# A change to a kernel

A Trainium2 kernel in raw Bass. Each change is traced through the code before it is run; then its result is given, and at the end why.

## The inputs

From the reference program:

~~~python
kernel_name = 'mk_cond_seq_d2_seqx_r4_1e7ce3'
~~~

The reference program's inputs, by name, type and shape:

~~~text
x: float32 [8, 256, 256]
cond_1024: float32 [8, 256]
mask_BxSxSx11_ik0: int32 [8, 256, 256, 11]
L0_cond_W_self: float32 [256, 512]
L0_cond_b_self: float32 [256]
L0_cond_w_bias: float32 [11]
L0_cond_b_bias: float32 []
L0_cond_Wq: float32 [2, 256, 256]
L0_cond_bq: float32 [2, 256]
L0_cond_Wk: float32 [2, 256, 256]
L0_cond_bk: float32 [2, 256]
L0_cond_Wout: float32 [2, 16, 16, 256]
L0_cond_bout: float32 [2, 256]
L1_cond_Wm: float32 [256, 1536]
L1_cond_bm: float32 [1536]
L1_cond_Lam_re: float32 [64]
L1_cond_Lam_im: float32 [64]
L1_cond_B_re: float32 [64, 256]
L1_cond_B_im: float32 [64, 256]
L1_cond_C_re: float32 [256, 64]
L1_cond_C_im: float32 [256, 64]
L1_cond_D_diag: float32 [256]
L1_cond_log_step: float32 [64]
L1_cond_Wc: float32 [256, 512]
L1_cond_bc: float32 [512]
L1_cond_W1: float32 [256, 1024]
L1_cond_b1: float32 [1024]
L1_cond_W2: float32 [1024, 256]
L1_cond_b2: float32 [256]
~~~

## The kernel

This version passes the check below. Parts that the changes do not touch are left out, as marked.

~~~python
from contextlib import ExitStack
import numpy as np
import concourse.bass as bass
from concourse import mybir
F32 = mybir.dt.float32
F32R = mybir.dt.float32r
I32 = mybir.dt.int32
ALU = mybir.AluOpType
ACT = mybir.ActivationFunctionType
AX_X = mybir.AxisListType.X
P = 128
B = 8
N = 256
F = 256
KT = F // P
NT = N // P
D = 2
H = 16
G = F // H
M = 20
L = 11
HM = H * M
HB = P // G
CH = 6
CR = CH * M
CHUNK_HEAD = (0, 6, 10)
CHUNK_COLS = ((0, 96), (96, 192), (192, 256))
NC = len(CHUNK_HEAD)
KV = B * M
GB = 4
GR = GB * M
S = 64
FF = 4 * F
FT = FF // P
NEG = -9000000000000000.0
EPS = 1e-5
ROUND = 12582912.0
TWO_PI = 6.283185307179586
# ... lines 39 to 44 left out
SIN_SCALE = 6.2831845
C_ID = 0
C_KMASK = C_ID + P
C_BSEL = C_KMASK + HB
C_KVSEL = C_BSEL + B
C_TIME = C_KVSEL + KV
C_SIGN = C_TIME + N
C_ROW = C_SIGN + 1
C_ONE = C_ROW + P
C_BIASROW = C_ONE + GR
C_LATE = C_BIASROW + 1
C_REP = C_LATE
C_VMASK = C_REP + D * HM
C_GSEL = C_VMASK + F
C_END = C_GSEL + GB * CR
# ... lines 60 to 90 left out
def build(nc, dram):
    ctx = ExitStack()
    with ctx:
        def sb(name, shape, dt=F32):
            return ctx.enter_context(nc.sbuf_tensor(name, shape, dt))
        def sem(name):
            return ctx.enter_context(nc.semaphore(name))
        def f32(ap):
            return ap.bitcast(F32)
        const = sb("const", [P, C_END])
# ... lines 101 to 106 left out
        wk, wq, wout = (stage[:, k].rearrange("p (k n) -> p k n", k=KT) for k in range(3))
# ... lines 108 to 110 left out
        w2 = stage[:, 2:4].rearrange("p a (b n) -> p (a b) n", n=F)
# ... lines 112 to 114 left out
        wk_h, wk_l, wout_h, wout_l = (g[:, k * FT // 2:(k + 1) * FT // 2].rearrange("p (k a) n -> p k (a n)", k=KT)
                                      for g in (gl_h, gl_l) for k in range(2))
        w1_h, w1_l = sb("w1_h", [P, KT, FF], F32R), sb("w1_l", [P, KT, FF], F32R)
        w2_h, w2_l = sb("w2_h", [P, FT, F], F32R), sb("w2_l", [P, FT, F], F32R)
        NMOD = 8 * KT
# ... lines 120 to 125 left out
        rows = sb("rows", [1, F + D * F])
# ... lines 127 to 136 left out
        skv_h, skv_l = sb("skv_h", [P, KT, KV], F32R), sb("skv_l", [P, KT, KV], F32R)
# ... lines 138 to 147 left out
        bwT = sb("bwT", [P, KT, 2, P])
        cri = sb("cri", [P, 2, F])
        cw = sb("cw", [P, 2, F])
        rot = sb("rot", [P, 2, N])
# ... lines 152 to 200 left out
        tb = [v[:, k] for v in (res, y2_kept, uT) for k in range(2)]
        ps = ctx.enter_context(nc.psum_tensor("ps", [P, 8, 512], F32))
        ROWS, FEAT, SCORE, PROB, B6, B7 = 0, 1, 2, 4, 6, 7
        VO = PROB, B7
        def bank(n, *dims):
            size = int(np.prod(dims))
            return ps[:, n, 0:size] if len(dims) == 1 else ps[:, n, 0:size].rearrange(
                "p (a b) -> p a b", a=dims[0])
        s_const, s_wselfq, s_rows, s_small, s_lam, s_bri, s_cri, s_wmod = (sem(n) for n in (
            "const_loaded", "wselfq_loaded", "rows_loaded", "small_loaded", "lam_loaded", "b_loaded",
            "c_loaded", "wmod_loaded"))
# ... lines 212 to 214 left out
        high = sem("high_parts")
        low, low_mlp = sem("low_parts"), sem("low_parts_mlp")
        at = {n: k + 1 for k, n in enumerate(split_order)}
# ... lines 218 to 220 left out
        cleared, consts_r, cond_ready, qw_ready, kv_sums, nzkv_ready = (sem(n) for n in (
            "cleared", "consts_rounded", "cond_part_ready", "qw_ready", "kv_sums", "nzkv_ready"))
        skv_ready, skv_hs, skv_ls, kh_ready, kh_copied = (sem(n) for n in (
            "skv_ready", "skv_h_ready", "skv_l_ready", "kh_ready", "kh_copied"))
        vo_ready, vo_hs, vo_ls, vo_spread, vo_copied = (sem(n) for n in (
            "vo_ready", "vo_h_ready", "vo_l_ready", "vo_spread", "vo_copied"))
        mod_ready, mod_copied, params_step = sem("mod_ready"), sem("mod_copied"), sem("params_ready")
        s5_step, turns, rot_ready, bw_ready, cw_ready, bwt_ready, bwt_copied = (sem(n) for n in (
            "s5_step", "turns_ready", "rot_ready", "bw_ready", "cw_ready", "bwt_ready", "bwt_copied"))
# ... lines 230 to 257 left out
        GIVEN = 1
        def waited(eng, signal, value):
            if not (isinstance(value, int) and value <= 0):
                eng.wait_ge(signal, value)
        def stepper(eng, chain):
            count = {}
            def step(ins, signal=chain):
                count[signal.name] = count.get(signal.name, 0) + 1
                ins.then_inc(signal, 1)
                eng.wait_ge(signal, count[signal.name])
            return step
        def all_turns(eng, turn):
            turn(2, 1, 0, None)
            with eng.Fori(0, B - 3) as i:
                turn(i + 3, i + 2, i + 1, i)
            turn(None, B - 1, B - 2, B - 3)
            turn(None, None, B - 1, B - 2)
            turn(None, None, None, B - 1)
        @block.sync
        def _(sp):
            def load_xT(u):
                waited(sp, x_low, u)
                sp.dma_start(xT[:], dram["xT"][bass.ds(u, 1)].rearrange("b p k n -> (b p) k n")).then_inc(s_xT, 16)
            def load_adj(u):
                waited(sp, counted, u)
                waited(sp, label_floats, u)
                sp.dma_start(adj[:], dram["adj"][bass.ds(u, 1)].rearrange("b p t l -> (b p) t l")).then_inc(s_adj, 16)
            def load_x(u):
                waited(sp, y_ready, u)
                sp.dma_start(x[:], dram["x"][bass.ds(u, 1)].rearrange("b (t p) f -> p (b t) f", p=P)).then_inc(s_x, 16)
            def store(u):
                sp.wait_ge(res_ready, GIVEN + u + 1)
                sp.dma_start(dram["out"][bass.ds(u, 1)].rearrange("b (t p) f -> p (b t) f", p=P), res[:]).then_inc(s_out, 16)
            for signal, count in ((ff_copied, KT), (ff_ready, KT), (res_ready, 1), (s_out, 16)):
                sp.sem_inc(signal, GIVEN * count)
            sp.dma_start(lam[:], dram["lam"]).then_inc(s_lam, 16)
            sp.dma_start(wself[:], dram["wself"]).then_inc(loaded["wself"], 16)
            sp.dma_start(xkv[:], dram["xkv"]).then_inc(loaded["xkv"], 16)
            load_xT(0)
            sp.dma_start(const[:, 0:C_LATE], dram["const"][:, 0:C_LATE]).then_inc(s_const, 16)
            for name in ("wk", "wq"):
                sp.dma_start(parts[name][0][:], dram[name]).then_inc(loaded[name], 16)
            load_adj(0)
            sp.dma_start(wout[:], dram["wout"]).then_inc(loaded["wout"], 16)
            sp.dma_start(const[:, C_LATE:C_END], dram["const"][:, C_LATE:C_END]).then_inc(s_const_late, 16)
            sp.dma_start(wmod[:], dram["wmod"]).then_inc(s_wmod, 16)
            load_x(0)
            for name, before in (("w1", "wq"), ("w2", "wout")):
                sp.wait_ge(low, at[before])
                if name == "w2":
                    sp.wait_ge(cond_ready, 1)
                sp.dma_start(parts[name][0][:], dram[name]).then_inc(loaded[name], 16)
            load_xT(1)
            load_adj(1)
            for u in (1, 2):
                load_xT(u + 1)
                load_adj(u + 1)
                load_x(u)
            with sp.Fori(0, B - 4) as i:
                load_xT(i + 4)
                load_adj(i + 4)
                load_x(i + 3)
                store(i)
            load_x(B - 1)
            for u in range(B - 4, B):
                store(u)
            sp.wait_ge(s_out, 16 * (GIVEN + B))
        @block.gpsimd
        def _(pool):
# ... lines 327 to 341 left out
            def x_parts(u):
                pool.wait_ge(x_high, u + 1)
                pool.tensor_tensor(x_l[:], xT[:], f32(x_h[:]), ALU.subtract).then_inc(x_low, 1)
            def label_weights(u):
                pool.wait_ge(label_floats, u + 1)
                pool.tensor_tensor(weighed[:], weighed[:], wbias[:].unsqueeze(1).broadcast_to([P, NT * D * M, L]),
                                   ALU.mult).then_inc(label_weighed, 1)
            def key_blocks(u):
                waited(pool, scored, NT * u)
                keys = kh[:, :, bass.ds(u * M, M)]
                pool.tensor_tensor(kbd[:], keys.unsqueeze(2).broadcast_to([P, D * KT, HB, M]),
                                   const[:, C_KMASK:C_KMASK + HB].unsqueeze(1).unsqueeze(3)
                                   .broadcast_to([P, D * KT, HB, M]), ALU.mult).then_inc(kbd_ready, 1)
            def value_blocks(u):
                waited(pool, attended, u)
                pool.tensor_tensor(vbd[0:CR, :, :], vo_all[0:CR, bass.ds(u, 1), :]
                                   .rearrange("p b (d f) -> p (b d) f", d=D),
                                   const[0:CR, C_VMASK:C_VMASK + F].unsqueeze(1).broadcast_to([CR, D, F]),
                                   ALU.mult).then_inc(vbd_ready, 1)
            def probabilities(u, t):
                pool.wait_ge(inverted, NT * u + t + 1)
                pool.tensor_tensor(soft[:, t], soft[:, t], srec[:, t].unsqueeze(2).broadcast_to([P, D * H, M]),
                                   ALU.mult).then_inc(probs_ready, 1)
            def rstd_of(u, k):
                pool.wait_ge(mv_s[k], NT * u + NT)
                pool.tensor_tensor(veps[:, k], mv[:, k, :, 1], eps[:], ALU.add).then_inc(veps_s[k], 1)
                pool.wait_ge(veps_s[k], u + 1)
                pool.tensor_tensor(rstd[:, k], veps[:, k], half[:], ALU.pow).then_inc(rstd_s[k], 1)
                pool.wait_ge(rstd_s[k], u + 1)
                pool.tensor_tensor(mrs[:, k], mv[:, k, :, 0], rstd[:, k], ALU.mult).then_inc(mrs_s[k], 1)
            def take_s5_params(u):
                waited(pool, a_ready, KT * u)
                pool.tensor_copy(cur_a[:], par_a[:, bass.ds(u, 1), :].rearrange("p b k -> p (b k)")).then_inc(cur_a_s, 1)
            def take_mlp_params(u):
                waited(pool, m_ready, KT * u)
                pool.tensor_copy(cur_f[:], par_f[:, bass.ds(u, 1), 0:4].rearrange("p b k -> p (b k)")).then_inc(cur_f_s, 1)
            def take_gate(u):
                pool.wait_ge(ff_copied, KT * (GIVEN + u))
                pool.tensor_copy(cur_g[:], par_f[:, bass.ds(u, 1), 4:8].rearrange("p b k -> p (b k)")).then_inc(cur_g_s, 1)
            def skip_term(u):
                pool.wait_ge(u_ready, KT * u + KT)
                pool.tensor_tensor(gdu[:], uT[:], cur_a[:, 6:6 + KT].unsqueeze(2).broadcast_to([P, KT, N]), ALU.mult)\
                    .then_inc(gdu_ready, 1)
            def mlp_low_part(name):
                whole, part_h, part_l = parts[name]
                pool.wait_ge(high, at[name])
                pool.tensor_tensor(part_l[:], whole[:], f32(part_h[:]), ALU.subtract).then_inc(low_mlp, 1)
            def turn(un, ua, ub, uc):
# ... lines 390 to 431 left out
            step(pool.tensor_tensor(fl, r, fh, ALU.subtract), turn_parts)
            pool.wait_ge(kh_copied, D * KT)
            pool.wait_ge(s_const, 16)
            key_blocks(0)
            pool.wait_ge(s_small, 16 * 2)
            label_weights(0)
            pool.wait_ge(vo_copied, 1)
            pool.wait_ge(s_const_late, 16)
            value_blocks(0)
            probabilities(0, 0)
            probabilities(0, 1)
            pool.wait_ge(rot_ready, 2)
            cs, sn = rot[:, 0, 1:2], rot[:, 1, 1:2]
            nr, ni, den, e, c2 = v(20), v(21), v(22), v(25), v(28)
# ... lines 446 to 466 left out
            x_parts(1)
            pool.wait_ge(vo_copied, B)
            pool.wait_ge(params_step, 11)
            all_turns(pool, turn)
        @block.scalar
        def _(act):
            def tokens_high(u):
                act.wait_ge(s_xT, 16 * u + 16)
                waited(act, feat_ready, u)
                act.activation(x_h[:], xT[:], ACT.Copy).then_inc(x_high, 1)
            def label_float(u):
                act.wait_ge(s_adj, 16 * u + 16)
                waited(act, label_sums, u)
                act.activation(weighed[:], adj[:], ACT.Copy).then_inc(label_floats, 1)
            def features_high(u):
                act.wait_ge(feat_ready, u + 1)
                act.activation(sf_h[:], bank(FEAT, KT, N), ACT.Copy).then_inc(feat_h, 1)
            def queries(u, d):
                act.wait_ge(q_ready, D * u + d + 1)
                for k in range(KT):
                    act.activation(qT[:, d, k], bank(ROWS + d, KT, N)[:, k], ACT.Identity,
                                   bias=bq[:, d * KT + k:d * KT + k + 1]).then_inc(q_copied, 1)
            def additive(u):
                act.wait_ge(addt_ready, u + 1)
                act.activation(addT[:], bank(PROB + 1, NT, P), ACT.Copy).then_inc(addt_copied, 1)
            def exponentials(u, t):
                act.wait_ge(shifted_s, NT * u + t + 1)
                act.activation(soft[:, t], soft[:, t], ACT.Exp).then_inc(exped, 1)
            def transposed(u, t):
                act.wait_ge(pt_ready, NT * u + t + 1)
                act.activation(pT[0:CR, t], ps[0:CR, PROB:PROB + D, 0:NC * P], ACT.Copy).then_inc(pt_copied, 1)
            def s5_input(u):
                act.wait_ge(lnt_ready[0], u + 1)
                act.wait_ge(cur_a_s, u + 1)
                for k in range(KT):
                    act.activation(uT[:, k], bank(B6, KT, N)[:, k], ACT.Identity, bias=cur_a[:, 2 + k:3 + k],
                                   scale=cur_a[:, k:k + 1]).then_inc(u_ready, 1)
            def mlp_input(u):
                act.wait_ge(lnt_ready[1], u + 1)
                act.wait_ge(cur_f_s, u + 1)
                waited(act, m_ls, u)
                for k in range(KT):
                    act.activation(mt[:, k], bank(B6, KT, N)[:, k], ACT.Identity, bias=cur_f[:, 2 + k:3 + k],
                                   scale=cur_f[:, k:k + 1]).then_inc(m_ready, 1)
            def gelus(u, q):
                if q == 0:
                    act.wait_ge(ff_ready, KT * (GIVEN + u))
                act.wait_ge(h_ready, FT // 2 * u + q + 1)
                for k in (2 * q, 2 * q + 1):
                    act.activation(gl[:, k], bank((PROB, B7)[q % 2], 2, N)[:, k % 2], ACT.Gelu_apprx_tanh,
                                   bias=b12[:, k:k + 1]).then_inc(gelu_s, 1)
                act.wait_ge(gelu_s, FT * u + 2 * q + 2)
                act.activation(gl_h[:, 2 * q:2 * q + 2], gl[:, 2 * q:2 * q + 2], ACT.Copy).then_inc(gl_hs, 1)
            def mlp_output(u):
                act.wait_ge(cur_g_s, u + 1)
                for k in range(KT):
                    act.wait_ge(ff_ready, KT * (GIVEN + u) + k + 1)
                    act.activation(ffT[:, k], ps[:, SCORE + k, 0:N], ACT.Identity, bias=cur_g[:, 2 + k:3 + k],
                                   scale=cur_g[:, k:k + 1]).then_inc(ff_copied, 1)
            def keep_y2(u):
                act.wait_ge(y2_ready, u + 1)
                act.wait_ge(res_ready, GIVEN + u)
                act.activation(y2_kept[:], y2[:], ACT.Copy).then_inc(y2_copied, 1)
            def turn(un, ua, ub, uc):
                if uc is not None:
                    gelus(uc, 0)
                if ua is not None:
                    features_high(ua)
                if ub is not None:
                    s5_input(ub)
                if uc is not None:
                    gelus(uc, 1)
                    keep_y2(uc)
                if ua is not None:
                    queries(ua, 0)
                    queries(ua, 1)
                    additive(ua)
                if uc is not None:
                    gelus(uc, 2)
                    gelus(uc, 3)
                if ua is not None:
                    exponentials(ua, 0)
                if un is not None:
                    label_float(un)
                    tokens_high(un)
                if ua is not None:
                    exponentials(ua, 1)
                    transposed(ua, 0)
                    transposed(ua, 1)
                if ub is not None:
                    mlp_input(ub)
                if uc is not None:
                    mlp_output(uc)
            def high_part(name):
                whole, part_h, _ = parts[name]
                act.wait_ge(loaded[name], 16)
                act.activation(part_h[:], whole[:], ACT.Copy).then_inc(high, 1)
            def copy_values(b):
                act.wait_ge(vo_spread, b + 1)
                act.activation(vo_all[0:CR, b], ps[0:CR, (B7, B6)[b % 2], :], ACT.Copy).then_inc(vo_copied, 1)
            act.dma_start(wselfq[:], dram["wselfq"]).then_inc(s_wselfq, 16)
            act.dma_start(condT[:], dram["condT"]).then_inc(s_cond, 16)
            act.dma_start(rows[:], dram["rows"]).then_inc(s_rows, 16)
            act.dma_start(small[:], dram["small"]).then_inc(s_small, 16)
            act.dma_start(lbias[:], dram["lbias"].broadcast_to([P, L + 1])).then_inc(s_small, 16)
            high_part("wself")
            high_part("xkv")
            tokens_high(0)
            high_part("wk")
            act.dma_start(bri[:], dram["b_ri"]).then_inc(s_bri, 16)
            act.dma_start(cri[:], dram["c_ri"]).then_inc(s_cri, 16)
            act.wait_ge(skv_ready, 1)
            act.activation(skv_h[:], bank(SCORE, KT, KV), ACT.Copy).then_inc(skv_hs, 1)
            high_part("wq")
            features_high(0)
            act.wait_ge(s_small, 16 * 2)
            for d in range(D):
                act.wait_ge(kh_ready, d + 1)
                for k in range(KT):
                    act.activation(kh[:, d * KT + k], bank(SCORE + 1 + d, KT, KV)[:, k], ACT.Identity,
                                   bias=bk[:, d * KT + k:d * KT + k + 1]).then_inc(kh_copied, 1)
            label_float(0)
            high_part("wout")
            queries(0, 0)
            queries(0, 1)
            for g in range(B // GB):
                act.wait_ge(vo_ready, g + 1)
                act.activation(vo_h[0:GR, g], ps[0:GR, VO[g], :], ACT.Copy).then_inc(vo_hs, 1)
            additive(0)
            act.wait_ge(turns, 2)
            for k in range(2):
                act.activation(rot[:, k], tb[4 + k], ACT.Sin, scale=SIN_SCALE).then_inc(rot_ready, 1)
            copy_values(0)
            exponentials(0, 0)
            exponentials(0, 1)
            high_part("w1")
            copy_values(1)
            transposed(0, 0)
            copy_values(2)
            transposed(0, 1)
            copy_values(3)
            tokens_high(1)
            label_float(1)
            for b in range(4, B):
                copy_values(b)
            high_part("w2")
            act.wait_ge(bwt_ready, 1)
            act.activation(bwT[:].rearrange("p k s q -> p (k s q)"), ps[:, 7, :], ACT.Copy).then_inc(bwt_copied, 1)
            all_turns(act, turn)
        @block.tensor
        def _(pe):
            def three(out, wh, wl, xh, xl, first, last):
                pe.matmul(out, wh, xh, start=first, stop=False, skip_group_check=True)
                pe.matmul(out, wh, xl, start=False, stop=False, skip_group_check=True)
                return pe.matmul(out, wl, xh, start=False, stop=last, skip_group_check=True)
            def rowsums(u):
                pe.wait_ge(x_high, u + 1)
                pe.wait_ge(x_low, u + 1)
                waited(pe, q_copied, D * KT * u)
                for k in range(KT):
                    for part in (x_h, x_l):
                        last = pe.matmul(bank(ROWS, N), ones_r[:], part[:, k], start=k == 0 and part is x_h,
                                         stop=k == KT - 1 and part is x_l)
                last.then_inc(row_sums, 1)
            def features(u):
                waited(pe, y_ready, u)
                for f in range(KT):
                    for k in range(KT):
                        cols = slice(f * P, (f + 1) * P)
                        three(bank(FEAT, KT, N)[:, f], wself_h[:, k, cols], wself_l[:, k, cols], x_h[:, k], x_l[:, k],
                              f == 0 and k == 0, False)
                pe.wait_ge(nz_ready, u + 1)
                for f in range(KT):
                    last = pe.matmul(bank(FEAT, KT, N)[:, f], qw[:, f * P:(f + 1) * P], nz[:], start=False,
                                     stop=f == KT - 1, skip_group_check=True)
                last.then_inc(feat_ready, 1)
            def queries(u, d):
                if d == 0:
                    pe.wait_ge(feat_h, u + 1)
                    pe.wait_ge(feat_l, u + 1)
                for f in range(KT):
                    cols = slice(d * F + f * P, d * F + (f + 1) * P)
                    for k in range(KT):
                        last = three(bank(ROWS + d, KT, N)[:, f], wq_h[:, k, cols], wq_l[:, k, cols],
                                     sf_h[:, k], sf_l[:, k], k == 0, k == KT - 1)
                last.then_inc(q_ready, 1)
            def additive(u):
                pe.wait_ge(add_ready, 2 * u + 2)
                waited(pe, pt_copied, NT * u)
                for t in range(NT):
                    last = pe.transpose(bank(PROB + 1, NT, P)[:, t], addn[:, t].rearrange("p d m -> p (d m)"), ident)
                last.then_inc(addt_ready, 1)
            def scores(u, t):
                if t == 0:
                    pe.wait_ge(kbd_ready, u + 1)
                    pe.wait_ge(q_copied, D * KT * (u + 1))
                    pe.wait_ge(addt_copied, u + 1)
                rows_t = slice(t * P, (t + 1) * P)
                for d in range(D):
                    out = ps[:, (SCORE, ROWS)[t] + d, 0:HM]
                    pe.matmul(out, addT[:, t], rep_r[:, d], start=True, stop=False, skip_group_check=True)
                    for k in range(KT):
                        last = pe.matmul(out[:, k * HB * M:(k + 1) * HB * M], qT[:, d, k, rows_t],
                                         kbd[:, d * KT + k].rearrange("p h m -> p (h m)"), start=False,
                                         stop=k == KT - 1, skip_group_check=True)
                last.then_inc(scored, 1)
            def prob_transposes(u, t):
                pe.wait_ge(probs_ready, NT * u + t + 1)
                waited(pe, pt_copied, NT * u + t)
                if t == 0:
                    waited(pe, gelu_s, FT * (u - 1) - 2)
                for d in range(D):
                    rows_of = soft[:, t, d * H:(d + 1) * H].rearrange("p h m -> p (h m)")
                    for c, h in enumerate(CHUNK_HEAD):
                        last = pe.transpose(ps[0:CR, PROB + d, c * P:(c + 1) * P],
                                            rows_of[:, h * M:h * M + CR], ident)
                last.then_inc(pt_ready, 1)
            def own_features(u):
                pe.wait_ge(shifted_s, NT * u + NT)
                for t in range(NT):
                    rows_t = slice(t * P, (t + 1) * P)
                    for k in range(KT):
                        out = ps[:, FEAT, t * F + k * P:t * F + (k + 1) * P]
                        pe.matmul(out, sf_h[:, k, rows_t], ident_r[:], start=t == 0 and k == 0, stop=False,
                                  skip_group_check=True)
                        pe.matmul(out, sf_l[:, k, rows_t], ident_r[:], start=False, stop=False,
                                  skip_group_check=True)
            def attend(u, t):
                if t == 0:
                    pe.wait_ge(vbd_ready, u + 1)
                pe.wait_ge(pt_copied, NT * u + t + 1)
                for d in range(D):
                    for c, (lo, hi) in enumerate(CHUNK_COLS):
                        last = pe.matmul(ps[:, FEAT, t * F + lo:t * F + hi], pT[0:CR, t, d, c * P:(c + 1) * P],
                                         vbd[0:CR, d, lo:hi], start=False,
                                         stop=t == NT - 1 and d == D - 1 and c == NC - 1, skip_group_check=True)
                if t == NT - 1:
                    last.then_inc(attended, 1)
            def ln_transposes(u, n):
                pe.wait_ge(ln_s[n], NT * u + NT)
                if n == 0:
                    waited(pe, m_ready, KT * u)
                for t in range(NT):
                    for k in range(KT):
                        last = pe.transpose(bank(B6, KT, N)[:, k, t * P:(t + 1) * P],
                                            ln[:, n, t, k * P:(k + 1) * P], ident)
                last.then_inc(lnt_ready[n], 1)
            def s5_in(u):
                pe.wait_ge(u_ready, KT * u + KT)
                for s in range(2):
                    for k in range(KT):
                        last = pe.matmul(bank(B6, 2, N)[:, s], bwT[:, k, s], uT[:, k], start=k == 0,
                                         stop=k == KT - 1)
                last.then_inc(bu_ready, 1)
            def s5_out(u):
                pe.wait_ge(cz_s, u + 1)
                for f in range(KT):
                    for s in range(2):
                        last = pe.matmul(bank(B6, KT, N)[:, f], cw[:, s, f * P:(f + 1) * P], cz[:, s],
                                         start=s == 0, stop=s == 1)
                last.then_inc(c_ready, 1)
            def s5_transposes(u):
                pe.wait_ge(a_ready, KT * (u + 1))
                for t in range(NT):
                    for k in range(KT):
                        last = pe.transpose(bank(B6, NT, F)[:, t, k * P:(k + 1) * P],
                                            aT[:, k, t * P:(t + 1) * P], ident)
                last.then_inc(at_ready, 1)
# ... lines 735 to 748 left out
            def mlp_down(u, q, ua):
                if q == 0 and ua is not None:
                    pe.wait_ge(shifted_s, NT * ua + 1)
                pe.wait_ge(gl_hs, FT // 2 * u + q + 1)
                pe.wait_ge(gl_ls, FT // 2 * u + q + 1)
                for f in range(KT):
                    cols = slice(f * P, (f + 1) * P)
                    for k in (2 * q, 2 * q + 1):
                        last = three(ps[:, SCORE + f, 0:N], w2_h[:, k, cols], w2_l[:, k, cols], gl_h[:, k],
                                     gl_l[:, k], k == 0, k == FT - 1)
                    if q == FT // 2 - 1:
                        last.then_inc(ff_ready, 1)
            def mlp_transposes(u):
                for k in range(KT):
                    pe.wait_ge(ff_copied, KT * (GIVEN + u) + k + 1)
                    for t in range(NT):
                        last = pe.transpose(bank(B7, NT, F)[:, t, k * P:(k + 1) * P],
                                            ffT[:, k, t * P:(t + 1) * P], ident)
                last.then_inc(fft_ready, 1)
            def turn(un, ua, ub, uc):
# ... lines 769 to 807 left out
                if ua is not None:
                    attend(ua, 1)
                if uc is not None:
                    mlp_down(uc, 3, ua)
                    mlp_transposes(uc)
                else:
                    pe.wait_ge(high, at["w2"])
                    pe.wait_ge(low_mlp, 2)
            pe.wait_ge(cleared, 4)
            pe.wait_ge(s_cond, 16)
            pe.wait_ge(s_wselfq, 16)
            for k in range(KT):
                pe.matmul(bank(B6, F), condT[:, k], wselfq[:, k], start=k == 0, stop=False)
            pe.wait_ge(s_rows, 16)
            pe.wait_ge(s_const, 16)
            pe.matmul(bank(B6, F), const[0:1, C_ROW:C_ROW + P], rows[:, 0:F], start=False, stop=True)\
                .then_inc(cond_ready, 1)
            pe.wait_ge(high, at["xkv"])
            pe.wait_ge(low, at["xkv"])
            for k in range(KT):
                for part in (xkv_h, xkv_l):
# ... lines 829 to 832 left out
            for f in range(KT):
                out, cols = bank(SCORE, KT, KV)[:, f], slice(f * P, (f + 1) * P)
                for k in range(KT):
                    three(out, wself_h[:, k, cols], wself_l[:, k, cols], xkv_h[:, k], xkv_l[:, k], k == 0, False)
                if f == 0:
                    pe.wait_ge(qw_ready, 3)
                    pe.wait_ge(nzkv_ready, 4)
                last = pe.matmul(out, qw[:, cols], nzkv[:], start=False, stop=True, skip_group_check=True)
            last.then_inc(skv_ready, 1)
            features(0)
            pe.wait_ge(high, at["wk"])
            pe.wait_ge(low, at["wk"])
            pe.wait_ge(skv_hs, 1)
            pe.wait_ge(skv_ls, 1)
            for d in range(D):
                for f in range(KT):
                    cols = slice(d * F + f * P, d * F + (f + 1) * P)
                    for k in range(KT):
                        last = three(bank(SCORE + 1 + d, KT, KV)[:, f], wk_h[:, k, cols], wk_l[:, k, cols],
                                     skv_h[:, k], skv_l[:, k], k == 0, k == KT - 1)
                last.then_inc(kh_ready, 1)
            pe.wait_ge(high, at["wq"])
            pe.wait_ge(low, at["wq"])
            queries(0, 0)
            queries(0, 1)
            pe.wait_ge(high, at["wout"])
            pe.wait_ge(low, at["wout"])
            pe.wait_ge(kh_copied, D * KT)
            for g in range(B // GB):
                out, keys = ps[0:GR, VO[g], :], slice(g * GR, (g + 1) * GR)
                for k in range(KT):
                    three(out, skv_h[:, k, keys], skv_l[:, k, keys], wout_h[:, k], wout_l[:, k], k == 0, False)
                pe.matmul(out, const[0:1, C_ONE:C_ONE + GR], rows[:, F:F + D * F], start=False, stop=True,
                          skip_group_check=True).then_inc(vo_ready, 1)
            def spread(b):
                if b == 0:
                    pe.wait_ge(consts_r, 3)
                    pe.wait_ge(vo_hs, B // GB)
                    pe.wait_ge(vo_ls, B // GB)
                if b >= 2:
                    pe.wait_ge(vo_copied, b - 1)
                if b == 1:
                    pe.wait_ge(mod_copied, 1)
                out = ps[0:CR, (B7, B6)[b % 2], :]
                pe.matmul(out, gsel_r[0:GR, b % GB], vo_h[0:GR, b // GB], start=True, stop=False)
                pe.matmul(out, gsel_r[0:GR, b % GB], vo_l[0:GR, b // GB], start=False, stop=True)\
                    .then_inc(vo_spread, 1)
            def modulations(tiles):
                for j in tiles:
                    for k in range(KT):
                        last = pe.matmul(bank(B6, NMOD, B)[:, j], wmod[:, k, j * P:(j + 1) * P],
                                         condT[:, k, 0:B], start=k == 0, stop=k == KT - 1, skip_group_check=True)
                if j == NMOD - 1:
                    last.then_inc(mod_ready, 1)
            pe.wait_ge(s_wmod, 16)
            pe.wait_ge(qw_ready, 3)
            modulations(range(0, NMOD // 2))
            additive(0)
            pe.wait_ge(consts_r, 2)
            scores(0, 0)
            scores(0, 1)
            spread(0)
            modulations(range(NMOD // 2, NMOD))
            own_features(0)
            prob_transposes(0, 0)
            spread(1)
            spread(2)
            prob_transposes(0, 1)
            attend(0, 0)
            spread(3)
            attend(0, 1)
            for b in range(4, B):
                spread(b)
            pe.wait_ge(bw_ready, 2)
            pe.wait_ge(vo_copied, B)
            for k in range(KT):
                for s in range(2):
                    last = pe.transpose(ps[:, B7, (2 * k + s) * P:(2 * k + s + 1) * P], bw[:, s, k * P:(k + 1) * P],
                                        ident)
            last.then_inc(bwt_ready, 1)
            pe.wait_ge(bwt_copied, 1)
            pe.wait_ge(cw_ready, 2)
            all_turns(pe, turn)
        @block.vector
        def _(dve):
            def nonzero(u):
                dve.wait_ge(row_sums, u + 1)
                dve.tensor_scalar(nz[0:64], ps[0:64, ROWS, 0:N], 0.0, const[0:64, bass.ds(u + C_BSEL, 1)],
                                  ALU.not_equal, ALU.mult).then_inc(nz_ready, 1)
            def features_low(u):
                dve.wait_ge(feat_h, u + 1)
                dve.tensor_tensor(sf_l[:], bank(FEAT, KT, N), f32(sf_h[:]), ALU.subtract).then_inc(feat_l, 1)
            def label_counts(u):
                dve.wait_ge(s_adj, 16 * u + 16)
                dve.tensor_reduce(count[:], adj[:], AX_X, ALU.add).then_inc(counted, 1)
            def label_biases(u):
                dve.wait_ge(counted, u + 1)
                dve.tensor_scalar(masked[:], count[:], 0.0, NEG, ALU.is_le, ALU.mult).then_inc(label_add, 1)
                dve.wait_ge(label_weighed, u + 1)
                dve.tensor_reduce(vbias[:], weighed[:], AX_X, ALU.add).then_inc(label_sums, 1)
                dve.wait_ge(label_sums, u + 1)
                dve.wait_ge(label_add, 2 * u + 1)
                dve.scalar_tensor_tensor(out=addv[:].rearrange("p t d m -> p (t d m)"), in0=vbias[:],
                                         scalar=bbias[:], in1=masked[:], op0=ALU.add, op1=ALU.add)\
                    .then_inc(label_add, 1)
                dve.wait_ge(label_add, 2 * u + 2)
                waited(dve, addt_ready, u)
                dve.tensor_copy(addn[:, :, :, 0:M].bitcast(F32R), addv[:]).then_inc(add_ready, 1)
                dve.wait_ge(add_ready, 2 * u + 1)
                dve.tensor_tensor(addn[:, :, :, M:2 * M].bitcast(F32R), addv[:], addn[:, :, :, 0:M],
                                  ALU.subtract).then_inc(add_ready, 1)
            def shift(u, t):
                dve.wait_ge(scored, NT * u + t + 1)
                first = (SCORE, ROWS)[t]
                s = ps[:, first:first + D, 0:HM].rearrange("p d (h m) -> p d h m", m=M)
                dve.tensor_reduce(smax[:, t].rearrange("p (d h) -> p d h", d=D), s, AX_X, ALU.max).then_inc(maxed, 1)
                dve.wait_ge(maxed, NT * u + t + 1)
                dve.tensor_tensor(soft[:, t].rearrange("p (d h) m -> p d h m", d=D), s,
                                  smax[:, t].rearrange("p (d h) -> p d h", d=D).unsqueeze(3)
                                  .broadcast_to([P, D, H, M]), ALU.subtract).then_inc(shifted_s, 1)
            def sums(u, t):
                dve.wait_ge(exped, NT * u + t + 1)
                dve.tensor_reduce(ssum[:, t], soft[:, t], AX_X, ALU.add).then_inc(summed, 1)
                dve.wait_ge(summed, NT * u + t + 1)
                dve.reciprocal(srec[:, t], ssum[:, t]).then_inc(inverted, 1)
            def residual(u):
                dve.wait_ge(attended, u + 1)
                dve.wait_ge(s_x, 16 * u + 16)
                dve.scalar_tensor_tensor(out=y[:], in0=bank(FEAT, NT, F), scalar=0.0, in1=x[:], op0=ALU.max,
                                         op1=ALU.add).then_inc(y_ready, 1)
            def statistics(u, n):
                v = (y, y2)[n]
                dve.wait_ge((y_ready, y2_ready)[n], u + 1)
                for t in range(NT):
                    dve.bn_stats(st[:, n, t], v[:, t]).then_inc(stats_s[n], 1)
            def aggregate(u, n, op):
                dve.wait_ge(stats_s[n], NT * u + NT)
                op()
                for t in range(NT):
                    dve.bn_aggr(mv[:, n, t], st[:, n, t]).then_inc(mv_s[n], 1)
            def normalize(u, n):
                v = (y, y2)[n]
                dve.wait_ge(mrs_s[n], u + 1)
                for t in range(NT):
                    dve.tensor_scalar(ln[:, n, t], v[:, t], rstd[:, n, t:t + 1], mrs[:, n, t:t + 1],
                                      ALU.mult, ALU.subtract).then_inc(ln_s[n], 1)
            def scan(u):
                dve.wait_ge(bu_ready, u + 1)
                dve.tensor_tensor(bu[:], bank(B6, 2, N), rot[:], ALU.mult).then_inc(bu_turned, 1)
                dve.wait_ge(bu_turned, u + 1)
                dve.tensor_tensor(zin[:], bu[:, 0], bu[:, 1], ALU.add).then_inc(zin_s, 1)
                dve.wait_ge(zin_s, u + 1)
                dve.tensor_tensor_scan(z[:], sc[:, 1:2].broadcast_to([P, N]), zin[:], 0.0, ALU.mult, ALU.add)\
                    .then_inc(z_s, 1)
                dve.wait_ge(z_s, u + 1)
                dve.tensor_tensor(cz[:], z[:].unsqueeze(1).broadcast_to([P, 2, N]), rot[:], ALU.mult)\
                    .then_inc(cz_s, 1)
            def gated(u):
                dve.wait_ge(c_ready, u + 1)
                dve.wait_ge(gdu_ready, u + 1)
                for k in range(KT):
                    dve.scalar_tensor_tensor(out=aT[:, k], in0=bank(B6, KT, N)[:, k], scalar=cur_a[:, 4 + k:5 + k],
                                             in1=gdu[:, k], op0=ALU.mult, op1=ALU.add).then_inc(a_ready, 1)
            def s5_residual(u):
                dve.wait_ge(at_ready, u + 1)
                waited(dve, y2_copied, u)
                dve.tensor_tensor(y2[:], bank(B6, NT, F), y[:], ALU.add).then_inc(y2_ready, 1)
            def mlp_high(u):
                dve.wait_ge(m_ready, KT * u + KT)
                waited(dve, h_ready, FT // 2 * u)
                dve.tensor_copy(m_h[:], mt[:]).then_inc(m_hs, 1)
            def mlp_low(u):
                dve.wait_ge(m_hs, u + 1)
                dve.tensor_tensor(m_l[:], mt[:], f32(m_h[:]), ALU.subtract).then_inc(m_ls, 1)
            def gelu_low(u, q):
                dve.wait_ge(gl_hs, FT // 2 * u + q + 1)
                two = slice(2 * q, 2 * q + 2)
                dve.tensor_tensor(gl_l[:, two], gl[:, two], f32(gl_h[:, two]), ALU.subtract).then_inc(gl_ls, 1)
            def result(u):
                dve.wait_ge(fft_ready, u + 1)
                dve.wait_ge(s_out, 16 * (GIVEN + u))
                dve.tensor_tensor(res[:], bank(B7, NT, F), y2_kept[:], ALU.add).then_inc(res_ready, 1)
            def turn(un, ua, ub, uc):
# ... lines 1016 to 1039 left out
                if ub is not None:
                    s5_residual(ub)
                    statistics(ub, 1)
                    aggregate(ub, 1, lambda: None if ua is None else sums(ua, 1))
                    normalize(ub, 1)
                if un is not None:
# ... lines 1046 to 1051 left out
                if ub is not None:
                    if ua is None:
                        mlp_low(ub)
                    else:
                        aggregate(ua, 0, lambda: mlp_low(ub))
                if uc is not None:
                    result(uc)
            def low_part(name):
                whole, part_h, part_l = parts[name]
                dve.wait_ge(high, at[name])
                dve.tensor_tensor(part_l[:], whole[:], f32(part_h[:]), ALU.subtract).then_inc(low, 1)
            low_part("wself")
            low_part("xkv")
            dve.wait_ge(x_high, 1)
            dve.tensor_tensor(x_l[:], xT[:], f32(x_h[:]), ALU.subtract).then_inc(x_low, 1)
            dve.wait_ge(cond_ready, 1)
            dve.tensor_copy(qw[:], bank(B6, F)).then_inc(qw_ready, 1)
            dve.wait_ge(qw_ready, 1)
            for r in (32, 96):
                dve.tensor_tensor(qw[r:r + 32], ps[r:r + 32, B6, 0:F], f32(qw[r:r + 32]), ALU.subtract)\
                    .then_inc(qw_ready, 1)
            bias_rows = const[64:P, C_BIASROW:C_BIASROW + 1]
            dve.wait_ge(s_const, 16)
            dve.tensor_copy(nz[64:P], bias_rows.broadcast_to([64, N])).then_inc(nzkv_ready, 1)
            dve.tensor_copy(nzkv[64:P], bias_rows.broadcast_to([64, KV])).then_inc(nzkv_ready, 1)
            dve.memset(f32(nz[0:64]), 0.0).then_inc(nzkv_ready, 1)
            dve.wait_ge(nzkv_ready, 3)
            dve.wait_ge(kv_sums, 1)
            dve.scalar_tensor_tensor(out=nzkv[0:64], in0=ps[0:64, B7, 0:KV], scalar=0.0,
                                     in1=const[0:64, C_KVSEL:C_KVSEL + KV], op0=ALU.not_equal, op1=ALU.mult)\
                .then_inc(nzkv_ready, 1)
            nonzero(0)
            low_part("wk")
            dve.wait_ge(skv_hs, 1)
            dve.tensor_tensor(skv_l[:], bank(SCORE, KT, KV), f32(skv_h[:]), ALU.subtract).then_inc(skv_ls, 1)
            low_part("wq")
            features_low(0)
            dve.tensor_copy(ident_r[:], ident).then_inc(consts_r, 1)
            label_counts(0)
            step = stepper(dve, tables_step)
            low_part("wout")
            dve.wait_ge(turn_parts, 1)
            time = const[:, C_TIME:C_TIME + N]
            T = lambda k: tb[k]
            step(dve.tensor_scalar(T(0), time, fh, None, ALU.mult))
            step(dve.tensor_scalar(T(1), T(0), ROUND, ROUND, ALU.add, ALU.subtract))
            step(dve.tensor_tensor(T(0), T(0), T(1), ALU.subtract))
            step(dve.tensor_scalar(T(2), time, fl, None, ALU.mult))
            step(dve.tensor_tensor(T(0), T(0), T(2), ALU.add))
            step(dve.tensor_scalar(T(3), T(0), 0.25, None, ALU.add))
            step(dve.tensor_scalar(T(1), T(0), ROUND, ROUND, ALU.add, ALU.subtract))
            step(dve.tensor_scalar(T(2), T(3), ROUND, ROUND, ALU.add, ALU.subtract))
            step(dve.tensor_tensor(T(4), T(3), T(2), ALU.subtract), turns)
            step(dve.tensor_tensor(T(5), T(0), T(1), ALU.subtract), turns)
            dve.wait_ge(s_const_late, 16)
            dve.tensor_copy(rep_r[:].rearrange("p d k -> p (d k)"), const[:, C_REP:C_REP + D * HM]).then_inc(consts_r, 1)
            dve.tensor_copy(gsel_r[:].rearrange("p b k -> p (b k)"), const[:, C_GSEL:C_GSEL + GB * CR])\
                .then_inc(consts_r, 1)
            dve.wait_ge(s_small, 16 * 2)
            label_biases(0)
            for g in range(B // GB):
                dve.wait_ge(vo_hs, g + 1)
                dve.tensor_tensor(vo_l[0:GR, g], ps[0:GR, VO[g], :], f32(vo_h[0:GR, g]), ALU.subtract)\
                    .then_inc(vo_ls, 1)
            shift(0, 0)
            shift(0, 1)
            sums(0, 0)
            sums(0, 1)
            label_counts(1)
            step = stepper(dve, params_step)
            dve.wait_ge(mod_ready, 1)
            dve.tensor_tensor(mod[:], bank(B6, NMOD, B), bmod[:].unsqueeze(2).broadcast_to([P, NMOD, B]),
                              ALU.add).then_inc(mod_copied, 1)
            dve.wait_ge(mod_copied, 1)
            shift_a, scale_a, gate_a, shift_f, scale_f, gate_f, scale_c, shift_c = (
                mod[:, KT * j:KT * j + KT] for j in range(8))
            pa = [par_a[:, :, KT * j:KT * j + KT].rearrange("p b k -> p k b") for j in range(4)]
            pf = [par_f[:, :, KT * j:KT * j + KT].rearrange("p b k -> p k b") for j in range(4)]
            per_feature = lambda j: b12[:, j:j + KT].unsqueeze(2).broadcast_to([P, KT, B])
            step(dve.tensor_scalar(pa[0], scale_a, 1.0, None, ALU.add))
            step(dve.tensor_copy(pa[1], shift_a))
            step(dve.tensor_copy(pa[2], gate_a))
            step(dve.tensor_tensor(pa[3], gate_a, per_feature(FT + KT), ALU.mult))
            step(dve.tensor_scalar(pt[:, 0], scale_f, 1.0, None, ALU.add))
            step(dve.tensor_scalar(pt[:, 1], scale_c, 1.0, None, ALU.add))
            step(dve.tensor_tensor(pf[0], pt[:, 0], pt[:, 1], ALU.mult))
# ... lines 1138 to 1157 left out
def kernel(x, cond_1024, mask_BxSxSx11_ik0, L0_cond_W_self, L0_cond_b_self, L0_cond_w_bias, L0_cond_b_bias,
# ... lines 1159 to 1164 left out
    def on_rows(a):
        a = np.asarray(a)
        return np.ascontiguousarray(a.reshape(a.shape[0] // P, P, -1).transpose(1, 0, 2))
    def columns(*vectors):
        return np.ascontiguousarray(np.concatenate([np.asarray(v).reshape(-1) for v in vectors]).reshape(-1, P).T)
# ... lines 1170 to 1176 left out
    def both_halves(re, im):
        return np.stack([np.concatenate([re, im]), np.concatenate([im, re])], axis=1)
# ... lines 1179 to 1203 left out
    dram = {n[3:]: nc.dram_tensor(n, a.shape, mybir.dt.from_np(a.dtype), kind="ExternalInput").ap()
            for n, a in arrays.items()}
    dram["out"] = nc.dram_tensor("out", (B, N, F), F32, kind="ExternalOutput").ap()
# ... lines 1207 to 1209 left out
~~~

## The check

Each version is built for the chip and then run in the instruction-level simulator with its race detector on. The run must end, and the outputs must be finite and agree with the reference within bounds. A version can fail by a data race, a semaphore race, a deadlock, NaN or inf, wrong values, a read of memory that it has not written, or a refusal by the build. The simulator fills memory that was never written with NaN and refuses most reads of bytes that still belong to an earlier tile.

## Change 1, to the kernel above

~~~diff
--- before.py
+++ after.py
@@ -534,7 +534,9 @@
                     features_high(ua)
                 if ub is not None:
                     s5_input(ub)
-                if uc is not None:
+                if uc is None:
+                    high_part("w2")
+                else:
                     gelus(uc, 1)
                     keep_y2(uc)
                 if ua is not None:
@@ -589,16 +591,16 @@
             high_part("wout")
             queries(0, 0)
             queries(0, 1)
+            act.wait_ge(turns, 2)
+            for k in range(2):
+                act.activation(rot[:, k], tb[4 + k], ACT.Sin, scale=SIN_SCALE).then_inc(rot_ready, 1)
+            additive(0)
+            exponentials(0, 0)
+            exponentials(0, 1)
             for g in range(B // GB):
                 act.wait_ge(vo_ready, g + 1)
                 act.activation(vo_h[0:GR, g], ps[0:GR, VO[g], :], ACT.Copy).then_inc(vo_hs, 1)
-            additive(0)
-            act.wait_ge(turns, 2)
-            for k in range(2):
-                act.activation(rot[:, k], tb[4 + k], ACT.Sin, scale=SIN_SCALE).then_inc(rot_ready, 1)
             copy_values(0)
-            exponentials(0, 0)
-            exponentials(0, 1)
             high_part("w1")
             copy_values(1)
             transposed(0, 0)
@@ -607,11 +609,10 @@
             copy_values(3)
             tokens_high(1)
             label_float(1)
+            act.wait_ge(bwt_ready, 1)
+            act.activation(bwT[:].rearrange("p k s q -> p (k s q)"), ps[:, 7, :], ACT.Copy).then_inc(bwt_copied, 1)
             for b in range(4, B):
                 copy_values(b)
-            high_part("w2")
-            act.wait_ge(bwt_ready, 1)
-            act.activation(bwT[:].rearrange("p k s q -> p (k s q)"), ps[:, 7, :], ACT.Copy).then_inc(bwt_copied, 1)
             all_turns(act, turn)
         @block.tensor
         def _(pe):
@@ -855,15 +856,6 @@
             pe.wait_ge(low, at["wq"])
             queries(0, 0)
             queries(0, 1)
-            pe.wait_ge(high, at["wout"])
-            pe.wait_ge(low, at["wout"])
-            pe.wait_ge(kh_copied, D * KT)
-            for g in range(B // GB):
-                out, keys = ps[0:GR, VO[g], :], slice(g * GR, (g + 1) * GR)
-                for k in range(KT):
-                    three(out, skv_h[:, k, keys], skv_l[:, k, keys], wout_h[:, k], wout_l[:, k], k == 0, False)
-                pe.matmul(out, const[0:1, C_ONE:C_ONE + GR], rows[:, F:F + D * F], start=False, stop=True,
-                          skip_group_check=True).then_inc(vo_ready, 1)
             def spread(b):
                 if b == 0:
                     pe.wait_ge(consts_r, 3)
@@ -884,33 +876,43 @@
                                          condT[:, k, 0:B], start=k == 0, stop=k == KT - 1, skip_group_check=True)
                 if j == NMOD - 1:
                     last.then_inc(mod_ready, 1)
-            pe.wait_ge(s_wmod, 16)
-            pe.wait_ge(qw_ready, 3)
-            modulations(range(0, NMOD // 2))
             additive(0)
             pe.wait_ge(consts_r, 2)
             scores(0, 0)
             scores(0, 1)
+            pe.wait_ge(high, at["wout"])
+            pe.wait_ge(low, at["wout"])
+            pe.wait_ge(kh_copied, D * KT)
+            for g in range(B // GB):
+                out, keys = ps[0:GR, VO[g], :], slice(g * GR, (g + 1) * GR)
+                for k in range(KT):
+                    three(out, skv_h[:, k, keys], skv_l[:, k, keys], wout_h[:, k], wout_l[:, k], k == 0, False)
+                pe.matmul(out, const[0:1, C_ONE:C_ONE + GR], rows[:, F:F + D * F], start=False, stop=True,
+                          skip_group_check=True).then_inc(vo_ready, 1)
+            pe.wait_ge(s_wmod, 16)
+            pe.wait_ge(qw_ready, 3)
+            modulations(range(0, NMOD // 2))
+            own_features(0)
             spread(0)
+            prob_transposes(0, 0)
             modulations(range(NMOD // 2, NMOD))
-            own_features(0)
-            prob_transposes(0, 0)
+            prob_transposes(0, 1)
             spread(1)
+            attend(0, 0)
             spread(2)
-            prob_transposes(0, 1)
-            attend(0, 0)
+            attend(0, 1)
             spread(3)
-            attend(0, 1)
-            for b in range(4, B):
-                spread(b)
             pe.wait_ge(bw_ready, 2)
-            pe.wait_ge(vo_copied, B)
+            pe.wait_ge(vo_copied, 4)
             for k in range(KT):
                 for s in range(2):
                     last = pe.transpose(ps[:, B7, (2 * k + s) * P:(2 * k + s + 1) * P], bw[:, s, k * P:(k + 1) * P],
                                         ident)
             last.then_inc(bwt_ready, 1)
             pe.wait_ge(bwt_copied, 1)
+            for b in range(4, B):
+                spread(b)
+            pe.wait_ge(vo_copied, B)
             pe.wait_ge(cw_ready, 2)
             all_turns(pe, turn)
         @block.vector
@@ -1089,7 +1091,6 @@
             dve.tensor_copy(ident_r[:], ident).then_inc(consts_r, 1)
             label_counts(0)
             step = stepper(dve, tables_step)
-            low_part("wout")
             dve.wait_ge(turn_parts, 1)
             time = const[:, C_TIME:C_TIME + N]
             T = lambda k: tb[k]
@@ -1105,18 +1106,18 @@
             step(dve.tensor_tensor(T(5), T(0), T(1), ALU.subtract), turns)
             dve.wait_ge(s_const_late, 16)
             dve.tensor_copy(rep_r[:].rearrange("p d k -> p (d k)"), const[:, C_REP:C_REP + D * HM]).then_inc(consts_r, 1)
+            dve.wait_ge(s_small, 16 * 2)
+            label_biases(0)
+            low_part("wout")
             dve.tensor_copy(gsel_r[:].rearrange("p b k -> p (b k)"), const[:, C_GSEL:C_GSEL + GB * CR])\
                 .then_inc(consts_r, 1)
-            dve.wait_ge(s_small, 16 * 2)
-            label_biases(0)
+            shift(0, 0)
+            shift(0, 1)
             for g in range(B // GB):
+                sums(0, g)
                 dve.wait_ge(vo_hs, g + 1)
                 dve.tensor_tensor(vo_l[0:GR, g], ps[0:GR, VO[g], :], f32(vo_h[0:GR, g]), ALU.subtract)\
                     .then_inc(vo_ls, 1)
-            shift(0, 0)
-            shift(0, 1)
-            sums(0, 0)
-            sums(0, 1)
             label_counts(1)
             step = stepper(dve, params_step)
             dve.wait_ge(mod_ready, 1)
~~~

### Trace

1. Hunks in order.
   - Scalar `turn`: `if uc is None: high_part("w2")`, touching `w2_h` and `high`.
   - Scalar prologue: rotation sines, `additive(0)` and both exponentials move ahead of the `vo_h` copies (`rot`, `addT`, `soft`, banks 4, 5 and 7).
   - Scalar: the `bwT` copy moves ahead of `copy_values(4..7)`; `high_part("w2")` leaves the prologue.
   - Tensor: the value matmuls move behind `scores(0, 1)`.
   - Tensor: modulations, `own_features`, `prob_transposes`, `attend` and `spread` are reordered; the `bwT` transposes precede `spread(4)`, with wait `vo_copied` 4.
   - Vector: `low_part("wout")` moves behind `label_biases(0)`; shifts precede the `vo_l` loop, which now holds `sums(0, g)`.

2. How often does `high_part("w2")` run? Only `turn(2, 1, 0, None)` has `uc` None; the Fori turns and the last three pass a real `uc`. So it runs once, and the `high` order stays wself, xkv, wk, wq, wout, w1, w2. The tensor queue asks `pe.wait_ge(high, at["w2"])` in that same turn's tail. Where GpSimd calls `mlp_low_part("w2")` is among the left-out lines, so that part cannot be settled.

3. Can `act.wait_ge(turns, 2)` block when placed ahead of `additive(0)`? On the vector queue the two `turns` steps follow `features_low(0)`, `label_counts(0)` and `turn_parts`; none of these needs `vo_hs`, `addt_copied` or `exped`. `turn_parts` is raised on GpSimd before its `kh_copied` wait. The printed lines give no cycle here.

4. `scores(0, 0)` writes banks 2 and 3 and no longer sits behind the explicit `kh_copied` wait. Bank 3 held keys for d=0. `scores` waits `kbd_ready` 1, and GpSimd raises that after `pool.wait_ge(kh_copied, D * KT)`, so the scalar reads are finished. Bank 2 was read under `skv_hs` and `skv_ls`, both waited before the key matmuls. `scores(0, 1)` writes banks 0 and 1 behind `q_copied` 4. Ordered.

5. Value matmuls write banks 4 and 7. Bank 4's keys are covered by the `kh_copied` wait that moved with them; bank 7's sums by `nzkv_ready` 4. `low` reaches `at["wout"]` after `label_biases(0)`, whose inputs (`label_weighed`, `counted`) do not need the values. `consts_r` still counts ident 1, rep 2, gsel 3, matching the waits for 2 and 3.

6. Vector loop: g=0 runs `sums(0,0)` on `exped` 1, then `vo_hs` 1; g=1 uses `exped` 2 and `vo_hs` 2. Scalar raises `exped` 1 and 2, then `vo_hs` 1 and 2. The exponentials need `shifted_s` 1 and 2, which come before the loop and need only `scored`. This progresses. `own_features(0)` writes bank 1 after `shifted_s` 2, so the shift reads are over.

7. Reordered tensor tail against the scalar queue. `spread(0)` waits `consts_r` 3, `vo_hs` 2 and `vo_ls` 2, writes bank 7 and raises `vo_spread` to 1. Scalar `copy_values(0)` raises `vo_copied` to 1; GpSimd then passes `pool.wait_ge(vo_copied, 1)`, runs `value_blocks(0)` and the probabilities, `probs_ready` 1 and 2. `prob_transposes(0, 0)` fills banks 4 and 5 and raises `pt_ready` to 1. The second half of the modulations follows in bank 6.

8. Next on the tensor queue is `prob_transposes(0, 1)`: `waited(pe, pt_copied, NT * u + t)` is a real wait for value 1. `pt_copied` is raised in `transposed`, and sync's GIVEN increments cover `ff_copied`, `ff_ready`, `res_ready` and `s_out` only. What must scalar do before `transposed(0, 0)`? Its order is `copy_values(0)`, `high_part("w1")`, `copy_values(1)`, `transposed(0, 0)`.

9. `copy_values(1)` starts with `act.wait_ge(vo_spread, b + 1)`, value 2. The second `vo_spread` increment comes from `spread(1)`, which the new tensor order places after `prob_transposes(0, 1)`. So tensor holds at `pt_copied` 0 needing 1, while scalar holds at `vo_spread` 1 needing 2. Each increment lies behind the other's wait. In the old order `spread(1)` and `spread(2)` preceded `prob_transposes(0, 1)`, which broke this cycle. The Trainium skill's PSUM page calls the ScalarE queue strict FIFO and says MATMULs start and complete in program order, so neither queue slips past.

10. Remaining place: the `bwT` transposes into bank 7 wait `vo_copied` 4, which covers `copy_values(2)`, the last bank 7 reader; `spread(4)` then waits `bwt_copied`. Sound, but never reached.

11. Weighing: the cycle in steps 8 and 9 rests wholly on printed lines and holds on every schedule, with no earlier race found. The unseen `mlp_low_part` call lies later or would only add another hang. The forecast is a deadlock in the prologue between the tensor and scalar queues.

Verdict before the run: it deadlocks (chance of passing: 3 in 100).

### Result

The version deadlocked.

~~~text
DeadlockException: Deadlock detected!
simulate(): machine quiescent with 30 timeline(s) still parked — deadlock:
  core 0 I-1022: parked on SemWait { wait: SyncWait { sync_type: semaphore, id: 181, ant_name: Some("pt_copied"), wait_mode: sem_ge_imm, wait_value: Some(1), wait_reg: None }, receive_overhead_ns: 29 }
  core 0 I-2153: parked on SemWait { wait: SyncWait { sync_type: semaphore, id: 182, ant_name: Some("attended"), wait_mode: sem_ge_imm, wait_value: Some(1), wait_reg: None }, receive_overhead_ns: 11 }
  core 0 I-299: parked on SemWait { wait: SyncWait { sync_type: semaphore, id: 189, ant_name: Some("mean_var_ready_0"), wait_mode: sem_ge_imm, wait_value: Some(2), wait_reg: None }, receive_overhead_ns: 35 }
[cut]
~~~

## Trying a fix

Steps 8 and 9 found this fault. I-1022, parked on `pt_copied` 1, is the tensor wait in `prob_transposes(0, 1)`; `attended` 1 and `mean_var_ready_0` 2 are likely followers, with the rest cut. Scalar must copy transpose 0 before `copy_values(1)`; swapping there preserves the new tensor order.

~~~diff
--- before.py
+++ after.py
@@ -603,6 +603,6 @@
             copy_values(0)
             high_part("w1")
+            transposed(0, 0)
             copy_values(1)
-            transposed(0, 0)
             copy_values(2)
             transposed(0, 1)
~~~

`transposed(0, 0)` needs only `pt_ready` 1, raised before the blocked wait. Tensor then reaches `spread(1)`, releasing `copy_values(1)`; `attend(0, 1)` still finds `transposed(0, 1)` behind `spread(2)`. No count or bank owner changes. The main remaining risk is the left-out `mlp_low_part("w2")`: called in the GpSimd prologue, it could wait on a scalar turn that itself needs GpSimd. Its place in the first turn seems likelier. Chance of passing: 82 in 100.

The patched version passed the check.

The patched version passed, so the swap cures the cycle; no line of the change is undone, though `copy_values(1)` now follows the wait for `pt_ready` 1. The patched version was not run on a chip. The cause's "must copy transpose 0 before `copy_values(1)`" is too strong: issuing `spread(1)` before `prob_transposes(0, 1)` breaks the cycle too. The forecast's place for `mlp_low_part("w2")` guessed at left-out lines.

## Why change 1 failed

The rule comes from the code: a queue parked on a wait cannot reach the later instruction that releases its partner. Before the change, tensor issued `spread(1)` and `spread(2)` ahead of `prob_transposes(0, 1)`, which protected the same scalar order. The Trainium skill's debugging page lists unsatisfiable semaphore waits among the causes of hangs, so a chip would hang too (not run).

The trace in hindsight. The forecast of a deadlock was right, and steps 8 and 9 decided it. Step 2 leaves the `mlp_low_part("w2")` call unsettled because its lines are left out, and step 11's "lies later or would only add another hang" is a guess. The patched version keeps the moved `high_part("w2")` and passed, so that move does not deadlock in the simulator. Step 10's order for bank 7 is likewise kept there and passed.

To carry over. When work is reordered on one queue or several, list the waits and increments of the queues involved in their new order, and check that no queue parks on a signal whose producer sits behind a wait for something the parked queue issues later, directly or through other queues.
